# A change to a kernel

A Trainium2 kernel in raw Bass. Each change is traced through the code before it is run; then its result is given, and at the end why.

## The inputs

From the reference program:

~~~python
kernel_name = 'mk_vit_tower_d1_tok_img1024_r4_1ed54f'
~~~

The reference program's inputs, by name, type and shape:

~~~text
x: float32 [64, 3, 224, 224]
L0_tok_W: float32 [768, 256]
L0_attn_in_w: float32 [256, 256]
L0_attn_in_b: float32 [256]
L0_attn_mod_w1: float32 [256, 1024]
L0_attn_mod_b1: float32 [1024]
L0_attn_mod_w2: float32 [1024, 256]
L0_attn_mod_b2: float32 [256]
L0_attn_kernel: float32 [256, 64]
L0_attn_out_w: float32 [256, 256]
L0_attn_out_b: float32 [256]
L0_ffn_base_W: float32 [256, 256]
L0_ffn_base_b: float32 [256]
L0_ffn_shared_A: float32 [16, 256]
L0_ffn_shared_B: float32 [256, 16]
L0_ffn_routed_A: float32 [6, 16, 256]
L0_ffn_routed_B: float32 [6, 256, 16]
L0_ffn_router_W: float32 [6, 256]
L0_ffn_router_b: float32 [6]
~~~

## The kernel

This version passes the check below. Parts that the changes do not touch are left out, as marked.

~~~python
from collections import namedtuple
from contextlib import ExitStack
import numpy as np
import concourse.bass as bass
from concourse import mybir
F32 = mybir.dt.float32
F32R = mybir.dt.float32r
I32 = mybir.dt.int32
U16 = mybir.dt.uint16
ACT = mybir.ActivationFunctionType
ALU = mybir.AluOpType
AX_X = mybir.AxisListType.X
# ... lines 13 to 18 left out
HID = 1024
# ... lines 20 to 26 left out
PAIR = 2
GROUPS = IMAGES // PAIR
GT = PAIR * N_TOK
KT = FLAT // P
DH = DIM // P
HC = HID // P
HALF = N_TOK // 2
NF = HALF + 1
NFP = NF + 1
BANK = 512
TILE = 128
TILES = 3
N_TILES = IMAGES * N_TOK // TILE
ROUNDS = GROUPS + 1
H_SLOTS = 12
X1_RING = 2 * GT
Y_TILES = 5
Y_RING = Y_TILES * TILE
CHUNKS = ((0, 1), (1, 2), (2, 4), (4, 6))
ALONE = 2
ROW = 3 * TILE + DIM
CONSTS = (DIM, DH, DH, HC, TILES * EXPERTS, TILES * EXPERTS * EXPERTS)
RSQRT_MAGIC, RSQRT_K1, RSQRT_K2 = 1595932665.0, 0.703952253, 2.38924456
TINY = 1.1754944e-38
LOG2_E, ROUND, LEAST_EXP, EXP_BIAS, EXP_UNIT = 1.4426950408889634, 1.5 * 2.0 ** 23, -87.0, 127.0, 2.0 ** 23
EXP2_POLY = (0.0001546734499, 0.001340038947, 0.009618036033,
             0.05550327361, 0.2402265108, 0.6931472066)
LN_STEPS = 16
# ... lines 55 to 66 stand in the diff
    return tuple(range(3 * d, min(3 * d + 3, N_TILES)))
def ring_spans(start, n, ring):
    done = 0
    while done < n:
        at = (start + done) % ring
        length = min(n - done, ring - at)
        yield done, at, length
        done += length
def in_range(g):
    return 0 <= g < GROUPS
def tower_program(nc: bass.Bass, first, x_first, x_second, x_third, x_fourth, x_rest, tok_w, in_w, w1, w2, taps_d, out_w,
                  base_wt, shared_d, route_w, routed_bt, consts_d, quad_consts_d, ident_d, dft_d, inverse_d, out):
    ctx = ExitStack()
    with ctx:
        def sb(name, shape, dt=F32):
            return ctx.enter_context(nc.sbuf_tensor(name, shape, dt))
        def sem(name):
            return ctx.enter_context(nc.semaphore(name))
        def pair(name, shape):
            return sb(name + "_h", shape, F32R), sb(name + "_l", shape, F32R)
        tokw_h, tokw_l = pair("tokw", [P, KT, DIM])
        inw_h, inw_l = pair("inw", [P, DH, DIM])
        w1_h, w1_l = pair("w1", [P, DH, HID])
        w2_h, w2_l = pair("w2", [P, HC, DIM])
        outw_h, outw_l = pair("outw", [P, DH, DIM])
        wide_h, wide_l = pair("wide", [P, DH, WIDE])
        routedb_h, routedb_l = pair("routedb", [ROUTED + 1, DIM])
        dft_h, dft_l = pair("dft", [NF, 2, NFP])
# ... lines 95 to 104 left out
        norm2 = sb("norm2", [P, TILES, DIM])
        x1_h, x1_l = pair("x1", [P, DH, X1_RING])
        x2_h, x2_l = pair("x2", [P, DH, TILES * TILE])
        x_proj = sb("x_proj", [P, DH, GT])
        gelu = sb("gelu", [P, HC, GT])
        gelu_h, gelu_l = pair("gelu", [P, HC, GT])
# ... lines 111 to 124 left out
        gate_cmp = norm2[:, :, :].rearrange("p t d -> p (t d)")[:, 0:2 * TILES * EXPERTS * EXPERTS]\
# ... lines 126 to 128 left out
        turned_halves = prod[:, :, :].bitcast(U16).rearrange("p x n -> p (x n)")
        turned_rows = turned_halves.rearrange("p (n m c) -> p n m c", m=DH, c=P)
        turned_halves = turned_halves.rearrange("p (b x n) -> p b x n", b=2, x=2)
        folded_halves = folded[:, :, :, :, :].bitcast(U16).rearrange("p m x i (t b) -> p m b (x i) t", b=2)
        whole = spec_y
        whole_halves = spec_y[:, :, :].bitcast(U16).rearrange("p x (n b) -> p x b n", b=2)
# ... lines 135 to 162 left out
        def quad_norm(t):
            return norm2[:, t, :] if t < TILES else x_proj[:, 0, 0:DIM]
# ... lines 165 to 170 left out
        rows_ps = ctx.enter_context(nc.psum_tensor("rows_ps", [P, 3, BANK], F32))
        rows_flat = rows_ps[:, :, :].rearrange("p b n -> p (b n)")
        def bank(i, use):
            return rotating[:, (USES * i + use) % 3]
        round_routes = rows_ps[:, :, DIM:WIDE]
        quad_out = ((rows_ps[:, 2], bank(GROUPS, OUT)), (rotating[:, 1], rotating[:, 2]))
        quad_turn = (rows_ps[:, 0:2], turn[:, :, :])
        quad_routes = [ps[:, 0:QUAD * ROUTE_COLS].rearrange("p (t c) -> p t c", t=QUAD)
                       for ps in (rows_ps[:, 2], rotating[:, 1])]
        last_inverted = [ps.rearrange("p (i x t) -> p i x t", i=PAIR, x=2) for ps in (rows_ps[:, 1, :], turn[:, 1, :])]
# ... lines 181 to 183 left out
        quad_base = ((rotating[:, 0], rows_ps[:, 0]), (turn[:, 0], turn[:, 1]))
        quad_turned = ((rotating[0:ROUTED, 2, 0:BANK // 2], rotating[0:ROUTED, 2, BANK // 2:BANK]),
                       (rows_ps[0:ROUTED, 1, 0:BANK // 2], rotating[0:ROUTED, 2, 0:BANK // 2]))
# ... lines 187 to 196 left out
        inverse_in = sem("inverse_in")
        quad_consts = sem("quad_consts")
        patches_in = sem("patches_in")
        result_out = sem("result_out")
        clock_ones = sem("clock_ones")
        table_zero = sem("table_zero")
        pad_zero = sem("pad_zero")
        ones_row = sem("ones_row")
        quad_ones_row = sem("quad_ones_row")
        quad_weights = sem("quad_weights")
        tok_w_hi = sem("tok_w_hi")
        weight_hi = sem("weight_hi")
        tok_w_lo = sem("tok_w_lo")
        weight_lo = sem("weight_lo")
        inw_lo = sem("inw_lo")
        w1_lo = sem("w1_lo")
        w2_hi = sem("w2_hi")
        w2_lo = sem("w2_lo")
        dve_first_norm = sem("dve_first_norm")
        dve_first_lo = sem("dve_first_lo")
        setup_mm = sem("setup_mm")
        spectrum_ready = sem("spectrum_ready")
        base_sum = sem("base_sum")
        pe_embed = sem("pe_embed")
        pe_turn_x1 = sem("pe_turn_x1")
        pe_in = sem("pe_in")
        pe_w1 = sem("pe_w1")
        pe_w2 = sem("pe_w2")
# ... lines 225 to 231 stand in the diff
        pe_out = sem("pe_out")
        pe_turn_x2 = sem("pe_turn_x2")
        pe_route = sem("pe_route")
        pe_turn_gated = sem("pe_turn_gated")
        pe_ffn = sem("pe_ffn")
        act_patches_hi = sem("act_patches_hi")
        act_norm1 = sem("act_norm1")
        act_quad_norm = sem("act_quad_norm")
        act_quad_x2 = sem("act_quad_x2")
        act_quad_exp = sem("act_quad_exp")
        act_quad_gated = sem("act_quad_gated")
        dve_quad_h = sem("dve_quad_h")
        dve_quad_norm = sem("dve_quad_norm")
        dve_quad_gated = sem("dve_quad_gated")
        dve_quad_result = sem("dve_quad_result")
        dve_last_fold = sem("dve_last_fold")
        dve_half_spec = sem("dve_half_spec")
        pool_half_spec = sem("pool_half_spec")
        dve_quad_x2 = sem("dve_quad_x2")
        dve_tile_gated = sem("dve_tile_gated")
        QUAD_GATE = 11
        pe_quad_out = sem("pe_quad_out")
        pe_quad_turn = sem("pe_quad_turn")
        pe_quad_routes = sem("pe_quad_routes")
        pe_quad_turned = sem("pe_quad_turned")
        pe_quad_ffn = sem("pe_quad_ffn")
        act_x1_hi = sem("act_x1_hi")
        act_in = sem("act_in")
        act_gelu = sem("act_gelu")
# ... lines 261 to 270 left out
        dve_norm2 = sem("dve_norm2")
# ... lines 272 to 295 left out
        flat_norm2 = norm2[:, :, :].rearrange("p t d -> p (t d)")
# ... lines 297 to 317 left out
        next_rows = [rows_ps[:, 2, 0:DIM], rows_ps[:, 2, DIM:2 * DIM], rows_flat[:, 0:DIM], rows_flat[:, DIM:2 * DIM]]
        def norm1_of(r, t):
            return norm1[:, t, :] if t < TILES else flat_proj[:, 2 * DIM:3 * DIM] if r == 0 else norm2[:, 0, :]
# ... lines 321 to 338 left out
        ORDER = [n for n in splits if n != "w2"]
        LATER = ORDER[2:]
        block = ctx.enter_context(nc.Block())
        @block.sync
        def _(sp):
# ... lines 344 to 353 left out
            def transpose_fold(g):
                for m in range(DH):
# ... lines 356 to 358 left out
                    sp.dma_start_transpose(turned_rows[:, :, m, :], half_rows[:, m]).then_inc(fold_turned, 16)
# ... lines 360 to 387 left out
            for i in range(1, GROUPS):
# ... lines 389 to 395 left out
                if in_range(i - 3):
# ... lines 397 to 405 left out
        def _(pool):
            def split_lo(n):
# ... lines 408 to 410 left out
                ins.then_inc(weight_lo, 1)
# ... lines 412 to 421 left out
            def gelu_lo(g, j):
                pool.wait_ge(act_gelu_hi, 4 * g + j + 1)
                pool.tensor_tensor(gelu_l[:, 2 * j:2 * j + 2, :], gelu[:, 2 * j:2 * j + 2, :],
                                   gelu_h[:, 2 * j:2 * j + 2, :].bitcast(F32), ALU.subtract)\
                    .then_inc(gelu_lo_early, 1)
# ... lines 427 to 462 left out
            for i in range(1, GROUPS):
                mid, tail = i - 1, i - 3
                if i == 1:
                    for n in LATER:
                        split_lo(n)
                else:
                    if in_range(tail):
                        pool.wait_ge(gate_done, tail + 1)
                    gelu_lo(mid, 0)
                    gelu_lo(mid, 1)
# ... lines 473 to 481 left out
            gelu_lo(last, 0)
            gelu_lo(last, 1)
# ... lines 484 to 489 left out
        def _(act):
            def split_hi(n):
# ... lines 492 to 494 left out
                for src, waiting, hi, lo in splits[n]:
                    ins = act.activation(hi, waiting, ACT.Copy)
                ins.then_inc(weight_hi, 1)
            def split_w2_hi(pieces):
                act.wait_ge(weight_in["w2"], 16 * len(splits["w2"]))
                for n in pieces:
                    src, waiting, hi, lo = splits["w2"][n]
                    act.activation(hi, waiting, ACT.Copy).then_inc(w2_hi, 1)
            def patches_hi(r, ks=range(KT)):
# ... lines 504 to 506 left out
                for k in ks:
                    act.activation(patches_h[:, k, 0:n], patches[:, k, 0:n], ACT.Copy).then_inc(act_patches_hi, 1)
            def first_normalise():
                act.wait_ge(dve_ln, LN_STEPS)
                for t in range(2):
                    act.activation(norm1[:, t, :], first_rows[t], ACT.Identity, bias=ln_tmp[:, 1, 0, t:t + 1],
                                   scale=ln_tmp[:, 0, 0, t:t + 1]).then_inc(act_norm1, 1)
            def normalise(r):
# ... lines 515 to 519 left out
                ins.then_inc(act_norm1, 1)
            def first_x1_hi():
                for m in range(DH):
                    act.wait_ge(pe_turn_x1, m + 1)
                    act.activation(x1_h[:, m, 0:BANK], turn[:, m, :], ACT.Copy).then_inc(act_x1_hi, 1)
            def x1_hi(r):
                tiles = intake_tiles(r)
                act.wait_ge(pe_turn_x1, r + 1)
                for off, at, n in ring_spans(tiles[0] * TILE, len(tiles) * TILE, X1_RING):
                    ins = act.activation(x1_h[:, :, at:at + n], turn[:, :, off:off + n], ACT.Copy)
                ins.then_inc(act_x1_hi, 1)
            def project(g, ms):
                for m in ms:
                    act.wait_ge(pe_in, DH * g + m + 1)
                    if m == 0:
                        if g > 0:
                            act.wait_ge(dve_mod, DH * g)
                        else:
                            act.wait_ge(consts_in, 16)
                    act.activation(x_proj[:, m, :], bank(g + 1, IN[m])[:, 0:GT], ACT.Identity,
                                   bias=in_bias[:, m:m + 1]).then_inc(act_in, 1)
            def gelu_tile(g, k):
                act.wait_ge(pe_w1, HC * g + k + 1)
                if g == 0 and k == 3:
                    act.wait_ge(w2_lo, len(splits["w2"]))
                if g > 0 and k in (0, 2):
                    act.wait_ge(gelu_lo_early, 2 * (g - 1) + k // 2 + 1)
                elif g > 0 and k in (4, 6):
                    act.wait_ge(gelu_lo_late, 2 * (g - 1) + k // 2 - 1)
                act.activation(gelu[:, k, :], bank(g + 1, UP[k])[:, 0:GT], ACT.Gelu,
                               bias=b1_bias[:, k:k + 1]).then_inc(act_gelu, 1)
            def gelu_hi(g, j):
                act.wait_ge(act_gelu, HC * g + 2 * j + 2)
                act.activation(gelu_h[:, 2 * j:2 * j + 2, :], gelu[:, 2 * j:2 * j + 2, :], ACT.Copy)\
                    .then_inc(act_gelu_hi, 1)
            def fold_halves(g, m):
                act.wait_ge(pool_fold, DH * g + m + 1)
                if g > 0 and m == 0:
# ... lines 558 to 574 stand in the diff
                act.activation(last_y_sin[:, m], last_inverted[m][:, :, 1, 0:NF], ACT.Copy).then_inc(act_y_sin, 1)
            def y_sine(g):
                for m in range(DH):
                    act.wait_ge(pe_idft, DH * g + m + 1)
                    act.activation(y_sin[:, m], inverted[:, m, :, 1, 0:NF], ACT.Copy).then_inc(act_y_sin, 1)
            def y_hi(g):
                for m in range(DH):
                    act.wait_ge(dve_y, DH * g + m + 1)
                    for off, at, n in ring_spans(g * GT, GT, Y_RING):
                        ins = act.activation(y_h[:, m, at:at + n],
                                             y[:, m].rearrange("p i t -> p (i t)")[:, off:off + n], ACT.Copy)
                    ins.then_inc(act_y_hi, 1)
            def x2_hi(d, ps, hi):
                n = len(output_tiles(d)) * TILE
                for m in range(DH):
                    act.wait_ge(pe_turn_x2, DH * d + m + 1)
                    act.activation(hi[:, m, 0:n], ps[:, m, 0:n], ACT.Copy).then_inc(act_x2_hi, 1)
            def last_fold_hi():
                for x in range(2):
                    act.wait_ge(pe_turn_fold, 1 + DH)
                    act.activation(fold_h[:, x, :], turn[0:NF, x, :], ACT.Copy).then_inc(act_fold_hi, 1)
            def last_y_hi():
                off, at, n = next(ring_spans((GROUPS - 1) * GT, GT, Y_RING))
                for m in range(DH):
                    act.wait_ge(dve_y, DH * (GROUPS - 1) + m + 1)
                    act.activation(y_h[:, m, at:at + n], y[:, m].rearrange("p i t -> p (i t)")[:, off:off + n],
                                   ACT.Copy).then_inc(act_y_hi, 1)
            def quad_normalise(q, ts):
# ... lines 603 to 608 left out
            def first_quad_tokens_out():
                for m in range(DH):
                    act.wait_ge(pe_quad_turn, m + 1)
                    act.activation(quad_x2[0][:, m, :], quad_turn[0][:, m, :], ACT.Copy).then_inc(act_quad_x2, 1)
            def last_quad_tokens_out():
                act.wait_ge(pe_quad_turn, DH + 2)
                act.activation(quad_x2[1][:, :, 2 * TILE:], last_turn[1], ACT.Copy).then_inc(act_quad_x2, 1)
# ... lines 616 to 620 left out
            def first_quad_gated_out():
                act.wait_ge(pe_quad_turned, 1)
                act.activation(quad_gated[0][0:ROUTED, :], rotating[0:ROUTED, 2, :], ACT.Copy)\
                    .then_inc(act_quad_gated, 1)
            def last_quad_gated_out():
                act.wait_ge(pe_quad_turned, 2)
                act.activation(quad_gated[1][0:ROUTED, 0:2 * TILE], quad_turned[1][0], ACT.Copy)\
                    .then_inc(act_quad_gated, 1)
            def gated_hi(d, ps):
                n = len(output_tiles(d)) * TILE
                act.wait_ge(pe_turn_gated, d + 1)
                act.activation(gated_h[0:ROUTED, 0:n], ps[0:ROUTED, 0:n], ACT.Copy).then_inc(act_gated_hi, 1)
            act.wait_ge(table_zero, 1)
            act.activation(gate_small[:, 1, :], gate_small[:, 0, :], ACT.Gelu)
            for n, (a, b) in enumerate(CHUNKS):
                act.wait_ge(first_in[n] if a < ALONE else tok_w_in[n], 16)
                act.activation(tokw_h[:, a:b, :], tokw_wait[n], ACT.Copy).then_inc(tok_w_hi, 1)
                if a >= ALONE:
                    act.wait_ge(first_in[n], 16)
                for k in range(a, b):
                    act.activation(patches_h[:, k, :], first_f[k], ACT.Copy).then_inc(act_patches_hi, 1)
            act.wait_ge(second_in, 16)
            for k in range(KT):
                act.activation(second_h[:, k, :], second_wait[:, k, :], ACT.Copy).then_inc(act_patches_hi, 1)
            split_hi("in_w")
            split_hi("w1")
            first_normalise()
            first_x1_hi()
            act.wait_ge(setup_mm, 2)
            for img in range(PAIR):
                ins = act.activation(spec_k[:, :, img * DIM:(img + 1) * DIM],
                                     rotating[0:NF, 1, :].rearrange("p (c n) -> p c n", c=2), ACT.Copy)
            ins.then_inc(spectrum_ready, 1)
            patches_hi(2, range(KT // 2))
            for i in range(1, GROUPS):
                mid, back, tail = i - 1, i - 2, i - 3
                if in_range(back):
                    fold_halves(back, 0)
                    project(mid, (0,))
                    fold_halves(back, 1)
                    project(mid, (1,))
                else:
                    project(mid, range(DH))
# ... lines 664 to 684 stand in the diff
                gelu_hi(mid, 3)
                if i == 1:
                    for n in LATER:
                        split_hi(n)
                if in_range(back):
                    y_sine(back)
                    y_hi(back)
# ... lines 692 to 700 stand in the diff
            gelu_tile(last, 0)
            gelu_tile(last, 1)
# ... lines 703 to 712 stand in the diff
            gelu_hi(last, 3)
            y_sine(last - 1)
            y_hi(last - 1)
            quad_normalise(0, (2, 3))
            last_fold_hi()
            first_quad_tokens_out()
            act.wait_ge(pe_idft, DH * last + 1)
            y_sine_half(0)
            quad_exp(0)
            act.wait_ge(pe_idft, DH * last + 2)
            y_sine_half(1)
            last_y_hi()
            first_quad_gated_out()
            quad_normalise(1, (2, 3))
            last_quad_tokens_out()
            quad_exp(1)
            last_quad_gated_out()
        @block.vector
        def _(dve):
            def first_rounds_lo():
                for n, (a, b) in enumerate(CHUNKS):
                    dve.wait_ge(tok_w_hi, n + 1)
                    dve.tensor_tensor(tokw_l[:, a:b, :], tokw_wait[n], tokw_h[:, a:b, :].bitcast(F32),
                                      ALU.subtract).then_inc(tok_w_lo, 1)
                    for k in range(a, b):
                        dve.wait_ge(act_patches_hi, k + 1)
                        dve.tensor_tensor(patches_l[:, k, :], first_f[k], patches_h[:, k, :].bitcast(F32),
                                          ALU.subtract).then_inc(dve_first_lo, 1)
# ... lines 741 to 748 left out
            def base_sums():
                dve.wait_ge(setup_mm, 2 + DH)
                dve.wait_ge(weight_in["base"], 16)
                for k in range(DH):
                    dve.tensor_tensor(base_wait[:, k, :], rows_ps[:, 1, k * DIM:(k + 1) * DIM], base_wait[:, k, :],
# ... lines 754 to 760 left out
            def keep_first_h(ts):
                dve.wait_ge(consts_in, 16)
                for t in ts:
                    if t < 2:
                        dve.wait_ge(act_norm1, 2)
# ... lines 766 to 776 left out
            def keep_next_h(n):
                slot = intake_tiles(2)[2 * n]
                if n == 0:
                    dve.wait_ge(act_norm1, 3)
                ps = rows_ps[:, 2 if n == 0 else 0, :].rearrange("p (t d) -> p t d", t=2)
# ... lines 782 to 919 left out
                link(dve.tensor_tensor(flat(1), flat(0), room.thr, ALU.is_gt))
                link(dve.tensor_reduce(room.wide[:, 3], room.cmp[:, 1], AX_X, ALU.add))
                link(dve.scalar_tensor_tensor(out=wide(4), in0=wide(3), scalar=1.5, in1=wide(2), op0=ALU.is_lt,
                                              op1=ALU.mult))
                link(dve.tensor_reduce(small(3), room.wide[:, 4], AX_X, ALU.add))
                link(dve.tensor_scalar(small(4), small(3), GATE_EPS, None, ALU.add))
                link(dve.reciprocal(small(5), small(4)))
                link(dve.tensor_tensor(room.wide[:, 5], room.wide[:, 4], over_experts(small(5), n),
                                       ALU.mult))
                assert done[0] == GATE_STEPS - EXP_STEPS
                hidden = routes[:, 0:n, 0:ROUTED].rearrange("p t (e r) -> p t e r", r=RANK)
                weight = room.wide[:, 5].rearrange("p t (e a) -> p t e a", a=1)\
                    .broadcast_to([P, n, EXPERTS, RANK])
                dve.tensor_tensor(room.gated.rearrange("p t (e r) -> p t e r", r=RANK), hidden, weight,
                                  ALU.mult).then_inc(gate_done, 1)
            def gelu_lo(g, j):
                dve.wait_ge(act_gelu_hi, 4 * g + j + 1)
                dve.tensor_tensor(gelu_l[:, 2 * j:2 * j + 2, :], gelu[:, 2 * j:2 * j + 2, :],
                                  gelu_h[:, 2 * j:2 * j + 2, :].bitcast(F32), ALU.subtract)\
                    .then_inc(gelu_lo_early if j < 2 else gelu_lo_late, 1)
            def modulate(g, m):
                dve.wait_ge(pe_w2, DH * g + m + 1)
                dve.wait_ge(act_in, DH * g + m + 1)
                if g > 0:
                    dve.wait_ge(pool_fold, DH * (g - 1) + m + 1)
                elif m == 0:
                    dve.wait_ge(inverse_in, 16)
                    dve.wait_ge(weight_lo, len(LATER))
# ... lines 948 to 956 stand in the diff
                dve.tensor_tensor(fold_l[:, :, :], rows[0:NF, :, :], fold_h[:, :, :].bitcast(F32),
                                  ALU.subtract).then_inc(dve_fold_lo, 1)
            def real_products(g):
                dve.wait_ge(pe_dft, g + 1)
                if g == 0:
                    dve.wait_ge(spectrum_ready, 1)
                dve.tensor_tensor(spec_y[0:NF, 0, :], turn[0:NF, 0, :], spec_k[:, 0, :], ALU.mult)
                dve.tensor_tensor(prod[0:NF, 0, :], turn[0:NF, 1, :], spec_k[:, 1, :], ALU.mult)
            def imaginary_products(g):
                dve.tensor_tensor(spec_y[0:NF, 1, :], turn[0:NF, 1, :], spec_k[:, 0, :], ALU.mult)
                dve.tensor_tensor(prod[0:NF, 1, :], turn[0:NF, 0, :], spec_k[:, 1, :], ALU.mult).then_inc(dve_spec, 1)
            def spectrum_of_y(g):
                dve.wait_ge(dve_spec, 3 * g + 1)
                dve.tensor_tensor(spec_y[0:NF, 0, :], spec_y[0:NF, 0, :], prod[0:NF, 0, :], ALU.subtract)\
                    .then_inc(dve_spec, 1)
                dve.tensor_tensor(spec_y[0:NF, 1, :], spec_y[0:NF, 1, :], prod[0:NF, 1, :], ALU.add)\
                    .then_inc(dve_spec, 1)
            def whole_y(g):
                for m in range(DH):
                    dve.wait_ge(act_y_sin, DH * g + m + 1)
                    dve.tensor_tensor(y[:, m, :, 0:NF], inverted[:, m, :, 0, 0:NF], y_sin[:, m], ALU.add)
                    dve.tensor_tensor(y[:, m, :, NF:N_TOK], inverted[:, m, :, 0, HALF - 1:0:-1],
                                      y_sin[:, m, :, HALF - 1:0:-1], ALU.subtract).then_inc(dve_y, 1)
            def y_lo(g):
                for m in range(DH):
                    dve.wait_ge(act_y_hi, DH * g + m + 1)
                    for off, at, n in ring_spans(g * GT, GT, Y_RING):
                        ins = dve.tensor_tensor(y_l[:, m, at:at + n],
# ... lines 985 to 996 left out
            def x2_lo(d, ps, hi, lo):
                n = len(output_tiles(d)) * TILE
                for m in range(DH):
                    dve.wait_ge(act_x2_hi, DH * d + m + 1)
                    dve.tensor_tensor(lo[:, m, 0:n], ps[:, m, 0:n], hi[:, m, 0:n].bitcast(F32), ALU.subtract)\
                        .then_inc(dve_x2_lo, 1)
# ... lines 1003 to 1121 left out
            def quad_finish(q, n):
                dve.wait_ge(pe_quad_ffn, 2 * q + n + 1)
                hs = pair_slots(q, n)
                dve.tensor_tensor(hs, quad_base[q][n].rearrange("p (t d) -> p t d", t=2), hs, ALU.add)\
                    .then_inc(dve_quad_result, 1)
            def finish(d, rows):
                tiles = output_tiles(d)
                slot, n = tiles[0] % H_SLOTS, len(tiles)
                dve.wait_ge(pe_ffn, d + 1)
                hs = h_sb[:, slot, :]
                dve.tensor_tensor(hs, rows[:, 0, 0:DIM], hs, ALU.add).then_inc(dve_first_row, 1)
                hs = h_sb[:, slot + 1:slot + n, :]
                dve.tensor_tensor(hs, rows[:, 1:n, 0:DIM], hs, ALU.add).then_inc(dve_result, 1)
            dve.memset(y_h[:, 0, 0:BANK].bitcast(F32), 1.0).then_inc(clock_ones, 1)
            first_rounds_lo()
            split_inw()
            stats = stats1(0)
            layer_norm_scales(0, stats, slice(0, 2), 2)
            half_normalise(0)
            keep_first_h((3, 0))
            first_x1_lo()
            dve.wait_ge(pe_embed, 4)
            keep_first_h((1, 2))
            split_w2()
            for i in range(1, GROUPS):
                mid, back, tail = i - 1, i - 2, i - 3
                if in_range(tail):
                    gate_range(tail, round_routes, round_room)
# ... lines 1150 to 1168 stand in the diff
                    y_lo(back)
                if i == 1:
                    base_sums()
                stats = stats1(i + 1)
                if i > 1:
                    keep_h(i + 1)
                if in_range(back):
                    add_mixer(back, rows_ps[:, 2], bank(i, OUT)[:, 0:DIM])
                    stats = stats2(back, 1)
                if in_range(back):
                    layer_norm_scales(i, stats, slice(0, 2), TILES)
                else:
                    layer_norm_scales(i, stats, slice(0, 2), 2)
                    half_normalise(2)
# ... lines 1183 to 1196 stand in the diff
            gate_exp(last - 2, round_room)
            gate(GATE_STEPS * (last - 2) + EXP_STEPS, round_routes, round_room)
            real_products(last - 1)
            gated_lo(last - 2, bank(GROUPS, TURN_GATED))
            imaginary_products(last - 1)
            gelu_lo(last, 2)
            spectrum_of_y(last - 1)
            gelu_lo(last, 3)
            finish(last - 2, rows_ps)
            whole_y(last - 1)
            y_lo(last - 1)
            dve.wait_ge(dve_y_lo, DH * last)
            modulate(last, 0)
            quad_mixer(0, 0, 0)
            quad_stats(0, 0, 0)
            quad_mixer(0, 1, 1)
            stats = quad_stats(0, 1, 1)
            layer_norm_scales(GROUPS, stats, slice(0, 2), 2)
            modulate(last, 1)
            last_fold()
            quad_normalise(0, (0, 1))
            last_fold_lo()
            half_products(0)
            half_products(1)
            quad_logits(0)
            whole_y_half(0)
            quad_ranks(0)
            whole_y_half(1)
# ... lines 1225 to 1244 left out
        def _(pe):
# ... lines 1246 to 1274 left out
            def embed(r, t):
                pe.wait_ge(pool_patches_lo, KT * (r - 1))
                for k in range(KT):
                    ins = embed_block(rows_flat[:, t * DIM:(t + 1) * DIM], patches_h, patches_l, t, k)
                if t > 0:
                    ins.then_inc(pe_embed, 2 if r == 2 else 1)
            def turn_x1(r):
                pe.wait_ge(act_norm1, max(r + 1, 2))
# ... lines 1283 to 1290 left out
            def turn_x2(d, ps, norm):
                if d < GROUPS:
                    pe.wait_ge(dve_norm2, d + 1)
                for m in range(DH):
                    for t in range(len(output_tiles(d))):
                        ins = pe.transpose(ps[:, m, t * TILE:(t + 1) * TILE], norm[:, t, m * P:(m + 1) * P],
                                           ident[:, :])
                    ins.then_inc(pe_turn_x2, 1)
# ... lines 1299 to 1302 left out
            def shared_products():
                pe.wait_ge(shared_in, 16)
                for k in range(DH):
                    pe.matmul(rows_ps[:, 1, k * DIM:(k + 1) * DIM], shared_a_sb[:, k * P:(k + 1) * P],
                              shared_bt_sb, start=True, stop=True).then_inc(setup_mm, 1)
            def project(g):
                x1 = slice((g % 2) * GT, (g % 2) * GT + GT)
                pe.wait_ge(dve_x1_lo, g + 2)
                for m in range(DH):
                    if m == 1:
                        pe.wait_ge(dve_mod, DH * g - 1)
                    for c in range(DH):
                        ins = mm3(bank(g + 1, IN[m])[:, 0:GT], inw_h[:, c, m * P:(m + 1) * P],
# ... lines 1316 to 1318 left out
            def first_project():
                x1 = slice(0, GT)
                for c in range(DH):
                    pe.wait_ge(dve_x1_lo, c + 1)
                    for m in range(DH):
                        ins = mm3(bank(1, IN[m])[:, 0:GT], inw_h[:, c, m * P:(m + 1) * P],
# ... lines 1325 to 1328 left out
            def mlp_up(g, k):
                x1 = slice((g % 2) * GT, (g % 2) * GT + GT)
                for c in range(DH):
                    ins = mm3(bank(g + 1, UP[k])[:, 0:GT], w1_h[:, c, k * P:(k + 1) * P],
                              w1_l[:, c, k * P:(k + 1) * P], x1_h[:, c, x1], x1_l[:, c, x1], c == 0, c == DH - 1)
                ins.then_inc(pe_w1, 1)
            def mlp_down(g, m, cs):
                if g == 0 and m == 0:
                    pe.wait_ge(w2_lo, len(splits["w2"]))
                for c in cs:
                    if m == 0 and c in (0, 2):
                        pe.wait_ge(gelu_lo_early, 2 * g + c // 2 + 1)
                    elif m == 0 and c in (4, 6):
                        pe.wait_ge(gelu_lo_late, 2 * g + c // 2 - 1)
                    ins = mm3(bank(g + 1, DOWN[m])[:, 0:GT], w2_h[:, c, m * P:(m + 1) * P],
                              w2_l[:, c, m * P:(m + 1) * P], gelu_h[:, c, :], gelu_l[:, c, :],
                              c == 0, c == HC - 1)
                if cs[-1] == HC - 1:
                    ins.then_inc(pe_w2, 1)
            def base_route(d, rows, hi, lo):
                pe.wait_ge(dve_x2_lo, DH * d + DH)
                for t in range(len(output_tiles(d))):
                    toks = slice(t * TILE, (t + 1) * TILE)
                    for c in range(DH):
                        ins = mm3(rows[:, t, 0:WIDE], hi[:, c, toks], lo[:, c, toks], wide_h[:, c, :],
                                  wide_l[:, c, :], c == 0, c == DH - 1)
                ins.then_inc(pe_route, 1)
            def turn_gated(d, ps):
                pe.wait_ge(gate_done, d + 1)
                for t in range(len(output_tiles(d))):
                    ins = pe.transpose(ps[0:ROUTED, t * TILE:(t + 1) * TILE], gated[:, t, :], ident[:, :])
                ins.then_inc(pe_turn_gated, 1)
            def routed(d, rows):
                pe.wait_ge(dve_gated_lo, d + 1)
                if d == 0:
                    pe.wait_ge(ones_row, 2)
                for t in range(len(output_tiles(d))):
                    toks = slice(t * TILE, (t + 1) * TILE)
                    ins = mm3(rows[:, t, 0:DIM], gated_h[:, toks], gated_l[:, toks], routedb_h[:, :],
                              routedb_l[:, :], False, True, onto_read=True)
                ins.then_inc(pe_ffn, 1)
# ... lines 1370 to 1500 left out
                              c == 0, c == DH - 1)
                return ins
            def mixer_tiles(d, two, one):
                tiles = output_tiles(d)
                mixer_out(tiles[0], two[:, 0:DIM])
                mixer_out(tiles[1], two[:, DIM:2 * DIM]).then_inc(pe_out, 1)
                if len(tiles) == 3:
                    mixer_out(tiles[2], one).then_inc(pe_out, 1)
            ones = y_h[:, 0, 0:BANK]
            pe.wait_ge(clock_ones, 1)
            keep_clock(rotating[:, 2], 7, ones)
            first_tiles()
            second_tile(0, first_rows[3]).then_inc(pe_embed, 1)
            second_tile(1, next_rows[0])
            pe.wait_ge(setup_in, 16)
            spectrum_products()
            pe.wait_ge(third_in, 16)
            third_tile((0, 1))
            pe.wait_ge(ident_in, 16)
            turn_x1(0)
            third_tile(range(2, KT)).then_inc(pe_embed, 1)
            for i in range(1, GROUPS):
                mid, back, tail = i - 1, i - 2, i - 3
                if i == 1:
                    pe.wait_ge(inw_lo, 1)
                    pe.wait_ge(dve_first_h, 1)
                    first_project()
# ... lines 1528 to 1539 stand in the diff
                pe.wait_ge(act_in, DH * mid + 1)
                mlp_up(mid, 1)
                pe.wait_ge(act_in, DH * mid + 2)
                mlp_up(mid, 2)
# ... lines 1544 to 1565 stand in the diff
                    pe.wait_ge(dve_first_h, 4)
                    shared_products()
                if i == 2:
# ... lines 1569 to 1600 stand in the diff
            pe.wait_ge(act_in, DH * last + 1)
            mlp_up(last, 1)
            pe.wait_ge(act_in, DH * last + 2)
            mlp_up(last, 2)
# ... lines 1605 to 1619 stand in the diff
            inverse_dft(last - 1)
            mlp_down(last, 0, range(2, HC))
            pe.wait_ge(act_gelu, HC * last + 8)
            pe.wait_ge(dve_result, last - 1)
            pe.wait_ge(dve_y_lo, DH * last)
            first_quad_out()
            mlp_down(last, 1, range(HC))
            pe.wait_ge(dve_y, DH * last)
            free = rotating[:, 1]
            pe.wait_ge(dve_mod, DH * last + 1)
            keep_clock(free, 2)
            last_turn_fold()
            first_quad_turn_x2()
            keep_clock(free, 1)
            last_dft()
            first_quad_routes()
            quad_base_products(0, (0,))
            pe.wait_ge(pool_half_spec, 2)
            last_inverse_dft(0)
            pe.wait_ge(dve_half_spec, 3)
            last_inverse_dft(1)
            pe.wait_ge(dve_mod, DH * last + 2)
            last_quad_out()
            quad_base_products(0, (1, 2))
            pe.wait_ge(dve_quad_h, 3)
            for t in range(QUAD):
                ins = quad_turn_gated(0, t)
            ins.then_inc(pe_quad_turned, 1)
# ... lines 1648 to 1678 left out
    earlier = np.tril(np.ones((EXPERTS, EXPERTS)), -1) * -TINY
# ... lines 1680 to 1739 left out
~~~

## The check

Each version is built for the chip and then run in the instruction-level simulator with its race detector on. The run must end, and the outputs must be finite and agree with the reference within bounds. A version can fail by a data race, a semaphore race, a deadlock, NaN or inf, wrong values, a read of memory that it has not written, or a refusal by the build. The simulator fills memory that was never written with NaN and refuses most reads of bytes that still belong to an earlier tile.

## Change 1, to the kernel above

~~~diff
--- before.py
+++ after.py
@@ -55,12 +55,12 @@
 GATE_STEPS = 25
 RANGE_STEPS = 7
 EXP_STEPS = 14
-IN, UP, TURN_GATED, OUT, DOWN = (0, 1), (2, 3, 4, 5, 6, 7, 9, 10), 8, 11, (12, 13)
+IN, UP, TURN_GATED, OUT, DOWN = (0, 1), (2, 3, 4, 5, 7, 8, 9, 10), 6, 11, (12, 13)
 USES = 14
 QUAD = 4
 QUADS = (tuple(range(N_TILES - 2 * QUAD, N_TILES - QUAD)), tuple(range(N_TILES - QUAD, N_TILES)))
 GateRoom = namedtuple("GateRoom", "n wide small cmp thr bias gated")
-TURN_AT = 5
+TURN_X2_AT, TURN_X1_AT = 3, 5
 def intake_tiles(r):
     return {0: (0, 1, 2, 3), 2: (4, 5, 6, 7)}[r] if r < 3 else (3 * r - 1, 3 * r, 3 * r + 1)
 def output_tiles(d):
@@ -225,7 +225,6 @@
         pe_turn_fold = sem("pe_turn_fold")
         act_halves = sem("act_halves")
         fold_turned = sem("fold_turned")
-        act_whole = sem("act_whole")
         dve_whole = sem("dve_whole")
         pe_dft = sem("pe_dft")
         pe_idft = sem("pe_idft")
@@ -558,17 +557,12 @@
                     act.wait_ge(pe_idft, DH * g)
                 act.activation(halves[:, m, :, :, 0:NF], folded_halves[:, m, :, :, 0:NF],
                                ACT.Copy).then_inc(act_halves, 1)
-            def sine_whole(g):
-                act.wait_ge(fold_turned, 32 * (g + 1))
-                act.activation(whole_halves[0:NF, 1], turned_halves[0:NF, :, 1, :],
-                               ACT.Copy).then_inc(act_whole, 1)
             def fold_hi(g):
                 if g == GROUPS - 2:
                     act.wait_ge(pe_turn_fold, 1)
                     rows = turn[0:NF, :, :]
                 else:
-                    act.wait_ge(act_whole, g + 1)
-                    act.wait_ge(dve_whole, g + 1)
+                    act.wait_ge(dve_whole, 2 * g + 2)
                     rows = whole[0:NF, :, :]
                 act.activation(fold_h[:, :, :], rows, ACT.Copy).then_inc(act_fold_hi, 1)
             def y_sine_half(m):
@@ -664,21 +658,19 @@
                 if i == 1:
                     split_w2_hi(range(len(splits["w2"])))
                 gelu_tile(mid, 0)
-                if in_range(back):
-                    sine_whole(back)
                 gelu_tile(mid, 1)
                 if i == 1:
                     patches_hi(2, range(KT // 2, KT))
+                gelu_hi(mid, 0)
                 gelu_tile(mid, 2)
-                gelu_hi(mid, 0)
                 gelu_tile(mid, 3)
-                gelu_tile(mid, 4)
                 if in_range(tail):
                     gated_hi(tail, bank(i, TURN_GATED))
                 if in_range(back):
                     fold_hi(back)
+                gelu_tile(mid, 4)
+                gelu_hi(mid, 1)
                 gelu_tile(mid, 5)
-                gelu_hi(mid, 1)
                 gelu_tile(mid, 6)
                 gelu_hi(mid, 2)
                 gelu_tile(mid, 7)
@@ -692,9 +684,9 @@
                 if i + 2 < ROUNDS:
                     patches_hi(i + 2)
                 normalise(i + 1)
-                x1_hi(i + 1)
                 if in_range(back):
                     x2_hi(back, rows_ps, x2_h)
+                x1_hi(i + 1)
             last = GROUPS - 1
             project(last, range(DH))
             fold_hi(last - 1)
@@ -703,10 +695,10 @@
             gelu_hi(last, 0)
             gelu_tile(last, 2)
             gelu_tile(last, 3)
+            gated_hi(last - 2, bank(GROUPS, TURN_GATED))
             gelu_tile(last, 4)
             gelu_hi(last, 1)
             gelu_tile(last, 5)
-            gated_hi(last - 2, bank(GROUPS, TURN_GATED))
             gelu_hi(last, 2)
             gelu_tile(last, 6)
             gelu_tile(last, 7)
@@ -948,9 +940,10 @@
                 dve.scalar_tensor_tensor(out=modulated[:, m, :, :].rearrange("p a t -> p (a t)"),
                                          in0=bank(g + 1, DOWN[m])[:, 0:GT], scalar=b2_bias[:, m:m + 1],
                                          in1=x_proj[:, m, :], op0=ALU.add, op1=ALU.mult).then_inc(dve_mod, 1)
-            def cosine_whole(g):
+            def join_fold(g):
                 dve.wait_ge(fold_turned, 32 * (g + 1))
-                dve.tensor_copy(whole_halves[0:NF, 0], turned_halves[0:NF, :, 0, :]).then_inc(dve_whole, 1)
+                for x in range(2):
+                    dve.tensor_copy(whole_halves[0:NF, x], turned_halves[0:NF, :, x, :]).then_inc(dve_whole, 1)
             def fold_lo(g):
                 dve.wait_ge(act_fold_hi, g + 1)
                 rows = turn if g == GROUPS - 2 else whole
@@ -1150,19 +1143,19 @@
                     gate_exp(tail, round_room)
                     gate(GATE_STEPS * tail + EXP_STEPS, round_routes, round_room)
                 if in_range(back):
-                    cosine_whole(back)
+                    join_fold(back)
                 if in_range(tail):
                     gated_lo(tail, bank(i, TURN_GATED))
                 if in_range(back):
                     fold_lo(back)
                 if in_range(tail):
                     finish(tail, rows_ps)
-                for j in range(0 if i == 1 else 2, 3):
-                    gelu_lo(mid, j)
                 if in_range(back):
                     real_products(back)
                     imaginary_products(back)
                     spectrum_of_y(back)
+                for j in range(0 if i == 1 else 2, 3):
+                    gelu_lo(mid, j)
                 gelu_lo(mid, 3)
                 if in_range(back):
                     whole_y(back)
@@ -1183,14 +1176,14 @@
                 if in_range(back):
                     normalise(back, norm2, 1)
                 modulate(mid, 0)
+                if in_range(back):
+                    x2_lo(back, rows_ps, x2_h, x2_l)
                 if i == 1:
                     keep_next_h(1)
                 x1_lo(i + 1)
                 if i == 1:
                     keep_next_h(0)
                 modulate(mid, 1)
-                if in_range(back):
-                    x2_lo(back, rows_ps, x2_h, x2_l)
             last = GROUPS - 1
             fold_lo(last - 1)
             gate_range(last - 2, round_routes, round_room)
@@ -1528,12 +1521,9 @@
                     pe.wait_ge(w1_lo, 2)
                     pe.wait_ge(spectrum_ready, 1)
                 else:
+                    if in_range(tail):
+                        base_route(tail, rows_ps, x2_h, x2_l)
                     project(mid)
-                if in_range(back):
-                    if back == 0:
-                        pe.wait_ge(weight_lo, len(LATER))
-                if in_range(tail):
-                    base_route(tail, rows_ps, x2_h, x2_l)
                 if in_range(mid - 1):
                     pe.wait_ge(dve_mod, DH * mid)
                 mlp_up(mid, 0)
@@ -1544,22 +1534,23 @@
                 pe.wait_ge(act_gelu, HC * mid + 1)
                 mlp_up(mid, 3)
                 pe.wait_ge(act_gelu, HC * mid + 2)
+                if in_range(tail):
+                    turn_gated(tail, bank(i, TURN_GATED))
+                pe.wait_ge(act_gelu, HC * mid + 3)
                 if i == 1:
                     pe.wait_ge(w1_lo, 3)
                 mlp_up(mid, 4)
-                pe.wait_ge(act_gelu, HC * mid + 3)
+                pe.wait_ge(act_gelu, HC * mid + 4)
                 mlp_up(mid, 5)
-                pe.wait_ge(act_gelu, HC * mid + 4)
-                if in_range(tail):
-                    turn_gated(tail, bank(i, TURN_GATED))
-                pe.wait_ge(act_gelu, HC * mid + 5)
-                mlp_up(mid, 6)
                 if in_range(tail):
                     routed(tail, rows_ps)
-                pe.wait_ge(act_gelu, HC * mid + 6)
-                mlp_up(mid, 7)
+                if back == 0:
+                    pe.wait_ge(weight_lo, len(LATER))
                 if in_range(back):
                     dft(back)
+                mlp_up(mid, 6)
+                pe.wait_ge(act_gelu, HC * mid + 5)
+                mlp_up(mid, 7)
                 if in_range(tail):
                     pe.wait_ge(dve_first_row, tail + 1)
                 if i == 1:
@@ -1569,32 +1560,36 @@
                     pe.wait_ge(base_sum, DH)
                     pe.wait_ge(dve_next_h, 2)
                 embed(i + 1, 0)
-                embed(i + 1, 1)
                 if in_range(back):
                     inverse_dft(back)
+                embed(i + 1, 1)
                 if in_range(tail):
                     pe.wait_ge(dve_result, tail + 1)
                 if i > 1:
                     embed(i + 1, 2)
+                pe.wait_ge(act_gelu, HC * mid + 6)
                 if in_range(back):
                     pe.wait_ge(dve_y_lo, DH * back + DH)
                     mixer_tiles(back, rows_ps[:, 2], bank(i, OUT)[:, 0:DIM])
                 pe.wait_ge(act_gelu, HC * mid + 7)
                 mlp_down(mid, 0, range(HC))
                 pe.wait_ge(act_gelu, HC * mid + 8)
-                turn_at = 2 if i == 1 else TURN_AT
-                mlp_down(mid, 1, range(turn_at))
-                if i >= 2:
+                turn_at = 2 if i == 1 else TURN_X1_AT
+                if in_range(back):
+                    mlp_down(mid, 1, range(TURN_X2_AT))
+                    pe.wait_ge(act_norm1, i + 1)
+                    turn_x2(back, rows_ps, norm2)
+                    mlp_down(mid, 1, range(TURN_X2_AT, turn_at))
                     pe.wait_ge(dve_y, DH * back + DH)
                     pe.wait_ge(dve_h, i - 1)
+                else:
+                    mlp_down(mid, 1, range(turn_at))
                 turn_x1(i + 1)
                 mlp_down(mid, 1, range(turn_at, HC))
-                if in_range(back):
-                    turn_x2(back, rows_ps, norm2)
             last = GROUPS - 1
+            base_route(last - 2, rows_ps, x2_h, x2_l)
             project(last)
             turn_fold(last - 1)
-            base_route(last - 2, rows_ps, x2_h, x2_l)
             pe.wait_ge(dve_mod, DH * last)
             mlp_up(last, 0)
             dft(last - 1)
@@ -1605,15 +1600,14 @@
             pe.wait_ge(act_gelu, HC * last + 1)
             mlp_up(last, 3)
             pe.wait_ge(act_gelu, HC * last + 2)
+            turn_gated(last - 2, bank(GROUPS, TURN_GATED))
+            pe.wait_ge(act_gelu, HC * last + 3)
             mlp_up(last, 4)
-            pe.wait_ge(act_gelu, HC * last + 3)
+            pe.wait_ge(act_gelu, HC * last + 4)
             mlp_up(last, 5)
-            pe.wait_ge(act_gelu, HC * last + 4)
-            turn_gated(last - 2, bank(GROUPS, TURN_GATED))
+            routed(last - 2, rows_ps)
+            mlp_up(last, 6)
             pe.wait_ge(act_gelu, HC * last + 5)
-            mlp_up(last, 6)
-            pe.wait_ge(act_gelu, HC * last + 6)
-            routed(last - 2, rows_ps)
             mlp_up(last, 7)
             pe.wait_ge(act_gelu, HC * last + 7)
             mlp_down(last, 0, (0, 1))
~~~

### Trace

1. Hunks in order.
- Constants: `TURN_GATED` goes from use 8 to use 6, `UP[4:6]` from 7, 9-ish places to 7, 8; `TURN_AT` splits into 3 and 5.
- `act_whole` and `sine_whole` go; `join_fold` on the vector queue copies both halves and increments `dve_whole` twice; `fold_hi` waits for `2 * g + 2`.
- Scalar queue: `gelu_hi(mid, 0)` earlier, `gelu_tile(mid, 4)` after `gated_hi`/`fold_hi`, `x2_hi` before `x1_hi`; `gated_hi` earlier in the tail.
- Vector queue: spectrum before `gelu_lo`; `x2_lo` before `x1_lo`.
- Tensor queue: `base_route` before `project`, new places for `turn_gated`, `routed`, `dft`, `inverse_dft`, new waits on `act_gelu`, and `turn_x2` before `turn_x1` behind `act_norm1 >= i + 1`. The tail follows.

2. Rotating banks. `bank` takes `(14 * i + use) % 3`, so use u needs use u-3 drained.
- UP0 (2) follows the prior DOWN1: `dve_mod, DH * mid`.
- UP1 and UP2 follow IN0 and IN1: `act_in` +1, +2.
- UP3 (5) follows UP0: `act_gelu` +1.
- TURN_GATED (6) follows UP1: +2 is waited.
- UP4 (7) follows UP2: +3. UP5 (8) follows UP3: +4.
- UP6 (9) follows the gated turn: no wait stands at it, but `routed` comes first with `pe.wait_ge(dve_gated_lo, d + 1)`. When no tail exists (i=1, 2) the earlier user is UP1, already drained.
- UP7 (10) follows UP4: +5. OUT (11) follows UP5: the new +6. DOWN0 and DOWN1 take +7 and +8.
Every reuse has its wait. The tail has the same pattern with `last`.

3. `join_fold`. Could `fold_hi` read a half-joined buffer? Two increments per group give 2, 4, 6, and the wait asks 2g+2, so both copies are complete. `fold_lo` on the same vector queue waits `act_fold_hi`, so its read of `whole` is behind both copies. `prod`, the source, is next written by `real_products`, later on that queue. The old `spec_y` reader, the previous inverse transform, is covered through `act.wait_ge(pe_idft, DH * g)` in `fold_halves`, then the halves and the transposed DMA; the sync lines that tie those are left out. The copied forms are 16-bit SBUF to SBUF, legal on this engine.

4. Deadlock in the first half of a round. Scalar order: gelu 0, 1, hi 0, gelu 2, 3, `gated_hi`, `fold_hi`, gelu 4. `gated_hi` needs `turn_gated`, which needs only +2 and `gate_done`. The tensor queue's +4 before UP5 is met by gelu 3. `routed` needs `gated_lo`, which follows `gate` and `join_fold`; `dft` needs `fold_lo`, behind `fold_hi`. `finish` needs `pe_ffn` from `routed`, ahead of `dft`. No cycle shows.

5. Second half. `inverse_dft` needs the spectrum, now ahead of `gelu_lo`; `y_sine` runs after gelu 7, whose matmul precedes the inverse. `mixer_tiles` needs `y_lo`. `turn_x2` needs `dve_norm2`, produced after `add_mixer`; `x2_hi` follows `normalise`. `modulate(mid, 0)` needs DOWN0, already issued, then `x2_lo`. The next `base_route` gets `dve_x2_lo`. This flows.

6. `base_route` before `project`: banks 0 and 1 of `rows_ps` still hold turned x2, but `dve_x2_lo, DH * d + DH` follows both the scalar and the vector reads. Bank 2 held mixer rows, read by `add_mixer` earlier on the vector queue. `weight_lo` is now waited at i=2 before `dft`, and the first `base_route` is at i=3. Ordered.

7. `embed(i + 1, 1)` shares bank 0 with tile 0, after `dve_first_row`; tile 2 and the mixer are after `dve_result`. `embed` 0's group has closed before tile 1's starts, so the cleared bits lose no sum, on the zero-region rule of the Trainium skill's "PSUM — Partial Sum Buffer". This is fine.

8. `turn_x2` writes `rows_ps[:, 0]` and `rows_ps[:, 1]`. Who still reads those banks? `embed(i + 1, t)` put its rows at `rows_flat[:, t * DIM:...]`: tiles 0 and 1 in bank 0, tile 2 in bank 1. Vector readers `stats1(i + 1)` and `keep_h(i + 1)` precede `normalise(back, norm2, 1)`, so `dve_norm2` covers them although `dve_h` is now waited later. The remaining candidate is the scalar `normalise(i + 1)`.

9. Does `pe.wait_ge(act_norm1, i + 1)` cover it? `first_normalise` increments twice, giving 2. The first loop trip runs `normalise(2)`: 3. At i=2 `normalise(3)` makes 4; at i=5 it makes 7. So completion of `normalise(i + 1)` is i+2, and `turn_x1(r)` confirms it with `max(r + 1, 2)`, which is i+2 for r=i+1. At i=2 the new wait asks 3, which round 1 already reached; at i=5 it asks 6, reached in round 4. The wait holds nothing from the current round.

10. Is anything else ordering it? `turn_x2`'s other wait, `dve_norm2`, comes from the vector queue, which after `layer_norm_scales` runs in parallel with the scalar `normalise`. Before the change `turn_x2` stood behind `turn_x1(i + 1)`, whose i+2 wait closed this; that cover is gone. The `dve_h` and `dve_y` waits come afterwards and are vector ones.

11. The body of `normalise` is left out. `first_normalise` reads `first_rows` in its place, and `keep_next_h` waits `act_norm1, 3` before it reads `rows_ps[:, 2]`, which fits a scalar reader of the embedding rows in PSUM. The only evident purpose of the new wait is that same reader. If `normalise` instead read `h_sb`, the wait would be idle and harmless. With a PSUM source, the transposes overwrite banks 0 and 1 under an unordered scalar read, and by the Trainium skill's PSUM page a tensor write against a scalar read in one bank and quadrant is a collision.

12. `x2_hi` before `x1_hi`, and `x2_lo` before `x1_lo`: `turn_x1` still waits `dve_y` before rewriting `turn`, and `project` takes `dve_x1_lo`. Order holds.

13. Weighing: banks, counts and cycles close except one wait that is a round short. The forecast is a data race on `rows_ps` banks 0 and 1 between `turn_x2(back)` and the scalar `normalise(i + 1)`, first at i=2; the doubt is the unseen source operand.

Verdict before the run: it fails with a data race (chance of passing: 32 in 100).

### Result

The version failed with a data race.

~~~text
PsumBankConflict: PSUM bank conflict (core 0): PE WRITE(rows_ps) and the earlier Activation READ(rows_ps) both use PSUM bank 5, partitions 0-31, and nothing orders them: the earlier instruction is Activation instruction #94 and engine PE is only synchronized with Activation instructions through #86.
Prior Instruction I-1371 : ACT Activation out=[dt.float32@norm1_set+256:[[768, 128], [1, 256]]] in=[dt.float32@rows_ps_set+256:[[1536, 128], [1, 256]], dt.float32@ln_tmp_set+7:[[90, 128], [1, 1]], dt.float32@ln_tmp_set+1:[[90, 128], [1, 1]], 0] func=ActivationFunctionType.Identity 
Current Instruction I-8782 :  PE Matmult wait:S[dve_norm2]>=1 out=[dt.float32@rows_ps_set:[[1536, 128], [1, 128]]] in=[dt.float32@ident_set:[[128, 128], [1, 128]], dt.float32@norm2_set:[[768, 128], [1, 128]]] start_tensor_calc=True stop_tensor_calc=True is_transpose=True tile_size=(128, 128) tile_position=(0, 0) 
~~~

## Trying a fix

Steps 9 to 11 hold. Activation instruction #94, reading `rows_ps_set+256` into `norm1_set+256`, is likely `normalise(3)`; the PE transpose waiting `dve_norm2` >= 1 is `turn_x2(0)`, synchronized only through #86. The new `act_norm1` wait must ask `i + 2`.

~~~diff
--- before.py
+++ after.py
@@ -1578,5 +1578,5 @@
                 if in_range(back):
                     mlp_down(mid, 1, range(TURN_X2_AT))
-                    pe.wait_ge(act_norm1, i + 1)
+                    pe.wait_ge(act_norm1, i + 2)
                     turn_x2(back, rows_ps, norm2)
                     mlp_down(mid, 1, range(TURN_X2_AT, turn_at))
~~~

At i=2 the wait asks for 4, which `normalise(3)` supplies, so both `rows_ps` banks are read before `turn_x2` writes. No cycle shows: `normalise(i + 1)` stands before `x2_hi` on the scalar queue, and `turn_x1(i + 1)` asks for the same count. The last trip asks for GROUPS + 1, which its own `normalise` reaches. The risk left is a second fault behind this early stop, among the moved banks or left-out lines; a pass is likely. Chance of passing: 85 in 100.

The patched version passed the check.

The run confirms that asking for `i + 2` orders `turn_x2` behind the scalar `normalise(i + 1)` in the simulator; the patched version was not run on a chip. The patch cures the fault. It gives up the overlap of the transposes with that `normalise`, and the rest of the change stays. The try rests on left-out lines in tying #94 to `normalise(3)` and in taking that `normalise` to read both banks; the message names a read in one bank only. No run tested the moved hunks one by one.

## Why change 1 failed

A replacement wait covers a read only when the count it asks for cannot be reached before that read is done. Here the wait asked for `i + 1`, which the previous round had already reached, while `normalise(i + 1)` brings the count to `i + 2`. This follows from the printed counts. In the kernel before the change, `turn_x2` stood after `turn_x1(i + 1)`, whose `max(r + 1, 2)` protected these lines. By the Trainium skill's PSUM page, a tensor write and a scalar read of one bank and quadrant at once collide, so a chip is exposed whenever the timing overlaps; not run.

The trace in hindsight. The forecast was right. Steps 8 to 10 decided it. A false detail stands in step 1: "from 7, 9-ish places to 7, 8"; the diff has `UP[4:6]` going from 6, 7 to 7, 8. Nothing later rests on it.

Step 11 rested on the left-out body of `normalise` and inferred a PSUM source; the message bears that out. A clash of the third tile's read in the next bank is likely, not named. The pass of the patched version leaves the closed checks unopposed in the simulator.

To carry over. When a PSUM write moves ahead of an instruction whose semaphore wait used to cover it, recount the replacement wait from the first increments and check that its count cannot be reached before the read that it must cover is done.
